# A change to a kernel

A Trainium2 kernel in raw Bass. Each change is traced through the code before it is run; then its result is given, and at the end why.

## The inputs

From the reference program:

~~~python
kernel_name = 'mk_adaln_ffn_d2_seqx_r4_a8d78d'
~~~

The reference program's inputs, by name, type and shape:

~~~text
x: float32 [8, 512, 256]
itok_B_0_3: int32 [8]
itok_B_0_8: int32 [8]
L0_cond_lora_A: float32 [4, 16, 256]
L0_cond_lora_B: float32 [4, 256, 16]
L0_cond_lang_embed: float32 [4, 256]
L0_ffn_clip_x: float32 [1]
L0_ffn_clip_down: float32 [1]
L0_ffn_w_gate: float32 [704, 256]
L0_ffn_w_up: float32 [704, 256]
L0_ffn_w_down: float32 [256, 704]
L1_cond_W1: float32 [10, 256, 64]
L1_cond_b1: float32 [10, 64]
L1_cond_W2: float32 [10, 64, 256]
L1_cond_b2: float32 [10, 256]
L1_cond_gamma: float32 [10, 256]
L1_cond_beta: float32 [10, 256]
L1_ffn_Wr: float32 [256, 9]
L1_ffn_Wg: float32 [9, 256, 704]
L1_ffn_Wu: float32 [9, 256, 704]
L1_ffn_Wd: float32 [9, 704, 256]
~~~

## The kernel

This version passes the check below. Parts that the changes do not touch are left out, as marked.

~~~python
from contextlib import ExitStack
import concourse.bass as bass
from concourse import mybir
P = 128
T = 4096
H = 256
I = 704
NB = 8
E = 9
REG = T + P
TILES = T * 2 // P + E - 1
DUMMY = E * REG
ROWS = DUMMY + P
PAY = 260
EW = 4 * I + 6 * H
# ... lines 16 to 22 left out
AX = mybir.AxisListType.X
# ... lines 24 to 30 left out
class Queues:
# ... lines 32 to 42 left out
    def put(self, eng, name, waits, build, by=1):
        self.wait(eng, [w for w in waits if w is not None])
        if name is None:
            self.lists[eng].append(build)
            return None
        if name not in self.sems:
            self.sems[name] = self.ctx.enter_context(self.nc.semaphore("s_" + name))
            self.count[name] = 0
        self.count[name] += by
        s = self.sems[name]
        self.lists[eng].append(lambda e: build(e).then_inc(s, by))
        return (name, self.count[name])
# ... lines 55 to 61 stand in the diff
        put, dma = q.put, q.dma
        Xs = nc.dram_tensor("rows", (ROWS, PAY), F32, kind="Internal").ap()
        big = ctx.enter_context(nc.sbuf_tensor("big", [P, E * EW], F32))
        small = ctx.enter_context(nc.sbuf_tensor("small", [P, 14000], F32))
        ps = ctx.enter_context(nc.psum_tensor("ps", [P, 8, 512], F32))
        psf = ps[:, :, :].rearrange("p a b -> p (a b)")
        bigf = big[:, :]
        bigh = bigf.bitcast(F16)
        def carve(base, at, shape, dt=F32):
            n = 1
            for s in shape:
                n *= s
            words = n if dt not in (BF16, F16) else (n + 1) // 2
            v = base[:, at[0]:at[0] + words]
            at[0] += words
            if dt != F32:
                v = v.bitcast(dt)
            if dt in (BF16, F16):
                v = v[:, 0:n]
            if len(shape) == 2:
                v = v.rearrange("p (a b) -> p a b", a=shape[0])
            if len(shape) == 3:
                v = v.rearrange("p (a b c) -> p a b c", a=shape[0], b=shape[1])
            return v
        a = [0]
        ident = carve(small, a, [P])
        onesf = carve(small, a, [P])
# ... lines 89 to 104 left out
        ids = carve(small, a, [16], I32)
        cl = carve(small, a, [2])
        sig = carve(small, a, [2])
        sc = carve(small, a, [16])
# ... lines 109 to 116 left out
        WrS = carve(small, a, [2, E])
# ... lines 118 to 127 left out
        xsc = carve(small, a, [8])
        spread = carve(small, a, [P])
        identh = carve(small, a, [P], F16)
        row5 = carve(small, a, [1])
        common = a[0] = a[0] + -a[0] % 8
# ... lines 133 to 139 stand in the diff
        wgT = carve(small, a, [2, 6 * P], BF16)
# ... lines 141 to 151 stand in the diff
        hq = carve(big, a7, [2, 6, 256], BF16)
# ... lines 153 to 159 stand in the diff
        vpe = carve(small, a, [2, 2])
# ... lines 161 to 167 stand in the diff
        exd = carve(small, a, [4])
        poh = carve(small, a, [8 * E])
        m1, k1, m2, k2, ws, rws = [carve(small, a, [4]) for _ in range(6)]
        pk = carve(small, a, [8])
        OH = carve(small, a, [2, 36], BF16)
# ... lines 173 to 179 stand in the diff
        GE = carve(small, a, [TILES, E])
        GA = carve(small, a, [TILES, E])
        tt9 = [carve(small, a, [E]) for _ in range(7)]
        t72 = [carve(small, a, [TILES]) for _ in range(3)]
# ... lines 184 to 186 left out
        U = [carve(small, a, [TILES]) for _ in range(3)]
# ... lines 188 to 191 left out
        xsT = [carve(small, a, [4, P], F16) for _ in range(2)]
# ... lines 193 to 224 left out
        k0 = put("pool", "const", [], lambda e: e.memset(ident, 0.0))
# ... lines 226 to 230 left out
        k0 = put("pool", "const", [], lambda e: e.memset(padT, 0.0))
# ... lines 232 to 248 left out
        k0 = put("pool", "const", [k0], lambda e: e.iota(padT[:, 259:260].bitcast(I32), [[0, 1]], base=T,
                 channel_multiplier=1))
        kid = put("pool", "const", [k0], lambda e: e.tensor_copy(identb, ident))
        kidh = put("pool", "const", [], lambda e: e.tensor_copy(identh, ident))
        for z in (wgT, wuT):
            kz = put("dve", "edge", [], lambda e, z=z: e.memset(z[:, :, I:6 * P], 0.0))
        put("dve", "edge", [], lambda e: e.memset(stg[64:128, 5, :], 1.0))
        kedge = put("dve", "edge", [], lambda e: e.memset(stu[64:128, 5, :], 1.0))
        hl = {}
# ... lines 258 to 270 left out
        def half_load(n, eng="sp"):
            k, j = divmod(n, 3)
            v, nm = slot_in(n), f"hp{n}" if n < AHEAD else f"hl{j if k < E - 1 else 3}"
            def load(e):
# ... lines 275 to 277 left out
                s_ = q.sems[nm]
                v3 = v.rearrange("p (c n) -> p c n", c=6)
                e.dma_start(v3[:, 0:5, :], Wd[x_, 0:640].rearrange("a (c p) n -> p (a c) n", p=P)).then_inc(s_, 16)
                e.dma_start(v3[0:64, 5, :], Wd[x_, 640:704].rearrange("a p n -> p (a n)")).then_inc(s_, 16)
                return e.dma_start(v3[64:128, 5, :], Wd[x_, 640:704].rearrange("a p n -> p (a n)"))
            if j == 2:
                if nm not in q.sems:
                    q.sems[nm] = ctx.enter_context(nc.semaphore("s_" + nm))
# ... lines 286 to 295 left out
        def expert(e, eng, k):
            if (eng, k) not in held:
                held[eng, k] = e.value_load(permI[0:1, k:k + 1], min_val=0, max_val=E - 1)
            return held[eng, k]
        def half_sum(n, waits=()):
            m = put("act", "hsum", [hl["in", n], *waits], lambda e: e.activation(
                halves_out(n)[0], slot_in(n), ACT.Square, accum_out=col(wsum, n)))
            hl["sum", n] = put("act", "hsum", [m], lambda e: e.activation(col(wsb, n), col(wsum, n), ACT.Copy))
# ... lines 304 to 310 stand in the diff
            m = put("dve", name, [m], lambda e: e.tensor_scalar(un, un, 2.0 ** -100, 2.0 ** -14, ALU.max, ALU.mult))
            return put("dve", name, [m], lambda e: e.reciprocal(scl, un))
        def half_scale(n):
            un = col(wun, n)
            m = put("dve", "hsc", [hl["top", n]], lambda e: e.tensor_scalar(
                un.bitcast(I32), top(n).bitcast(I32), 1, EXPO, ALU.logical_shift_right, ALU.bitwise_and))
            m = put("dve", "hsc", [m], lambda e: e.tensor_scalar(un, un, 2.0 ** -113, 2.0 ** 49, ALU.max, ALU.mult))
            hl["sc", n] = m = put("dve", "hsc", [m], lambda e: e.reciprocal(col(wsc, n), un))
# ... lines 319 to 323 left out
        def half_lo(n, part=(0, 1)):
# ... lines 325 to 327 left out
            hl["lo" if part[-1] else "lo0", n] = m = put("dve", "hlo", [hl["hi", n]], lambda e: e.scalar_tensor_tensor(
                lo[:, a_:b_], slot_in(n)[:, a_:b_], col(wsc, n), hi[:, a_:b_], ALU.mult, ALU.subtract))
            if n % 3 == 2 and part[-1] == 1:
                hl["lo", n] = put("dve", "hlo", [m], lambda e: e.tensor_copy(lo[64:128, 5 * H:6 * H], hi[64:128, 5 * H:6 * H]))
        def unscale(n):
            k, j = divmod(n, 3)
            src = col(wun if j == 2 else wunx, n)
            t0 = -(-16 * k // 3)
            hl["U", n] = put("dve", "U", [hl["sc", n], hl.get(("x", n)), hl.get(("U", n - 3)), tk["one_of"]], lambda e: e.scalar_tensor_tensor(
# ... lines 337 to 342 stand in the diff
        lx = []
        cdone = [None] * NB
        tdone = [None] * NB
        def load_x(b, waits):
            lx.append(dma("sp", f"xin{b % 2}", waits, lambda e: e.dma_start(
                xin[:, b % 2], xT[:, :, 512 * b:512 * b + 512].rearrange("c p n -> p c n"))))
        lora = []
        def load_lora(b):
            def three(e):
                v = e.value_load(ids[0:1, b:b + 1], min_val=0, max_val=3)
                s = q.sems[f"lora{b}"]
                e.dma_start(AT[:, b:b + 1, :], loraA[bass.ds(v, 1)].rearrange("a p k -> p a k")).then_inc(s, 16)
                e.dma_start(BT[0:16, b:b + 1, :], loraB[bass.ds(v, 1)].rearrange("a r d -> r a d")).then_inc(s, 16)
                return e.dma_start(embS[:, b:b + 1, :], emb[bass.ds(v, 1)].rearrange("a p k -> p a k"))
            q.sems[f"lora{b}"] = ctx.enter_context(nc.semaphore(f"s_lora{b}"))
# ... lines 358 to 370 left out
        lg = load_w("wg", stg, wg)
        load_lora(0)
        load_lora(1)
        load_x(1, [])
        lu = load_w("wu", stu, wu)
        project(0)
# ... lines 377 to 382 stand in the diff
        dma("sp", "clip", [], lambda e: e.dma_start(cl[:, 0:1], clips[0].partition_broadcast(P)))
        lcl = dma("sp", "clip", [], lambda e: e.dma_start(cl[:, 1:2], clips[1].partition_broadcast(P)))
        def quant_w(j, st, n, qb, landed, free):
            m = put("dve", "wq", [landed, kedge], lambda e: e.tensor_reduce(swg[:, j, 0:n], st, AX, ALU.max,
# ... lines 387 to 389 left out
            m = put("dve", "wq", [m], lambda e: e.reciprocal(rwg[:, j, 0:n], swg[:, j, 0:n]))
# ... lines 391 to 396 left out
        ev = {}
# ... lines 398 to 420 left out
        def expand(b):
# ... lines 422 to 426 left out
            for k in range(2):
                cdone[b] = put("act", "cT", [pc[b], lora[b]], lambda e, b=b, k=k: e.activation(
                    cT[:, b, 512 * k:512 * k + 512], ps[:, 2 + 2 * (b % 2) + k, :], ACT.Identity,
                    bias=embS[:, b, k:k + 1]))
# ... lines 431 to 436 left out
        for i in range(2, NB + 1):
            if i < NB:
                project(i)
            if i == 3:
                quant(2)
            kmx = expand(i - 1)
# ... lines 443 to 458 stand in the diff
            return put("dve", "sc", [m], lambda e: e.reciprocal(sc[:, col + 1:col + 2], sc[:, col:col + 1]))
        kx = scale(0, mx, kmx, 0)
        for j in range(2):
            kcs = put("dve", "cs", [kx], lambda e, j=j: e.tensor_scalar(cs[:, j, :], swg[:, j, :], sc[:, 0:1], None, ALU.mult))
        S = 16
        first_done = [pc[NB - 1], tdone[NB - 1], cdone[NB - 1]]
        tk = {}
        def mk(kind, s):
# ... lines 467 to 480 stand in the diff
            if name not in q.sems:
                q.sems[name] = ctx.enter_context(nc.semaphore("s_" + name))
                q.count[name] = 0
            q.count[name] += 80
            tk["par", b] = dma("sp", name, [*(first_done if b < 3 else []), mk("aff", 2 * b - 5)], params)
        def load_xk(s):
            tk["xk", s] = dma("sp", f"xk{s % 2}", [*(first_done if s < 2 else []), mk("x1T", s - 2)], lambda e: e.dma_start(
                xk[:, s % 2, :].rearrange("p (c n) -> p c n", c=2),
# ... lines 489 to 493 left out
        xqd, gu_use = {}, {}
        sil, prod, freeu = {}, {}, {}
        def quant_x(b):
            m = put("act", "xm", [kx, cdone[b]], lambda e: e.activation(cT[:, b, :], cT[:, b, :], ACT.Copy, bias=MAGIC,
                                                                       scale=sc[:, 1:2]))
            m = put("dve", "xq", [m, gu_use.get(b - 2)], lambda e: e.tensor_scalar(
                xq[:, b % 2, :], cT[:, b, :], MAGIC + 127.0, MAGIC, ALU.min, ALU.subtract))
# ... lines 501 to 512 stand in the diff
                                lambda e, j=j, k=k, wT=wT, w=w, s=s, b=b, c=c: e.matmul(
                                    ps[0:w, 4 * j + s, :], wT[:, k, P * c:P * c + w],
                                    xq[:, b % 2, 512 * k:512 * k + 512], start=(k == 0), stop=(k == 1)))
                gu_use[b] = m
                sil[n] = put("act", "sil", [m, kcs, prod.get(n - 4)], lambda e, w=w, s=s, c=c: e.activation(
                    sgb[0:w, s, :], ps[0:w, s, :], ACT.Silu, scale=cs[0:w, 0, c:c + 1]))
                if c in (0, 2, 4):
                    freeu[n] = k = put("act", "ub", [m, kcs, prod.get(n - 4)], lambda e, s=s, c=c, n_=n // 2: e.activation(
# ... lines 521 to 530 left out
                if b == NB - 1 and c == 4:
# ... lines 532 to 534 left out
            for c0, c1, o in ((0, 6, b),) if b < NB - 1 else ((4, 6, NB),):
                khm = put("dve", "hmx", [prod[n - 1], pooled], lambda e, b=b, c0=c0, c1=c1, o=o: e.tensor_reduce(
                    hmx[:, o:o + 1], hB[:, b, c0:c1], AXY, ALU.max, apply_absolute_value=True))
# ... lines 538 to 543 stand in the diff
            tk["hy", s] = put("act", "hy", [kh], lambda e: e.activation(v, v, ACT.Copy, bias=MAGIC, scale=sc[:, 3:4]))
            if s >= EARLY:
                tk["hu", s] = put("act", "hy", [tk["hy", s], mk("pd", s - 2), kneg, *l0], lambda e: e.activation(
                    hq[:, s % 2], v, ACT.Relu, bias=negm))
# ... lines 548 to 557 left out
        def st_down(s):
            for k in range(2):
                for c in range(6):
                    w = CW[c]
                    tk["pd", s] = put("pe", "pd", [*l0, mk("hq", s), mk("x1T", s - 2)], lambda e, k=k, c=c, w=w: e.matmul(
                        ps[:, s % 2, 256 * k:256 * k + 256], wdT[0:w, c, P * k:P * k + P], hq[0:w, s % 2, c, :],
                        start=(c == 0), stop=(c == 5)))
        def st_x1T(s):
            for k in range(2):
# ... lines 567 to 582 stand in the diff
                out[256 * s:256 * s + 256, :].rearrange("(t p) n -> p t n", p=P), v.rearrange("p (t n) -> p t n", t=2)))
        def st_hd(s):
# ... lines 585 to 607 stand in the diff
            tk["rstd", s] = put("pool", "rstd", [m, mk("aff", s - 2)], lambda e: e.tensor_tensor(
                rstd[:, r, :], vpe[:, r, :], mhalf, ALU.pow))
            tk["id", s] = put("pool", "id", [*scattered_rows(b - 4)], lambda e: e.iota(
# ... lines 611 to 617 stand in the diff
            for t in range(2):
                tk["aff", s] = put("dve", "aff", [tk["rstd", s], tk["g", s], tk["bsc", b]], lambda e, t=t: e.scalar_tensor_tensor(
                    pv[:, t, 0:H], pv[:, t, 0:H], rstd[:, r, t:t + 1], bS[:, b % 3, :], ALU.mult, ALU.add))
# ... lines 621 to 644 stand in the diff
            return put("dve", name, waits, lambda e: e.tensor_tensor(o, i0, i1, op))
        def red(name, waits, o, i0, op):
# ... lines 647 to 664 stand in the diff
            m = tt("rt", [m], Eq, L2, bc(m2), ALU.is_equal)
            m = tt("rt", [m], Eq, Eq, D4, ALU.mult)
            m = red("rt", [m], k2, Eq, ALU.max)
            mo2 = tt("rt", [m], oh2, D4, bc(k2), ALU.is_equal)
            o3 = OH[:, b % 2, :].rearrange("p (t n) -> p t n", t=4)
            tk["oh", b] = tt("rt", [mo2, mk("rk", b - 2)], o3, oh1, oh2, ALU.add)
        def st_rank(b):
            oh = OH[:, b % 2, :]
# ... lines 673 to 679 stand in the diff
            tk["place", b] = tt("rt", [tk["rk", b], k0, mk("route", b - 1)], pos,
                                ps[:, 6, 128:164].rearrange("p (t n) -> p t n", t=4),
                                base.rearrange("p (a n) -> p a n", a=1).to_broadcast([P, 4, E]), ALU.add)
            tk["pos", b] = tt("rt", [tk["place", b]], base, ps[:, 6, 192:201], base, ALU.add)
        def st_route2(b):
            pv = pay[b % 4]
# ... lines 686 to 694 left out
            tk["route", b] = put("dve", "rt", [m4], lambda e: e.tensor_copy(pv[:, :, 258], pk[:, 0:4]))
        def st_scatter(b, half):
            for t in range(2 * half, 2 * half + 2):
                for k in range(2):
                    tk["sc", b, t] = dma("pool", f"sc{b % 4}{t}", [tk["route", b], tk["aff", 2 * b + half], tk["id", 2 * b + half]], lambda e, t=t, k=k:
                        e.indirect_dma_start(out=Xs[:, :], out_offset=bass.IndirectOffsetOnAxis(
                            ap=posI[b % 4][:, k, t:t + 1], axis=0), in_=pay[b % 4][:, t, :], in_offset=None))
                scattered.append(tk["sc", b, t])
        scattered = []
        kgb = None
        for r, v in enumerate((gam, bet)):
            kgb = dma("sp", "gb", l0, lambda e, r=r, v=v: e.dma_start(gb[0:80, r, :], v.rearrange("a (u n) -> (a u) n", n=32)))
# ... lines 707 to 717 stand in the diff
                "p (n a) -> p n a", a=1).to_broadcast([P, E, E])
        def st_perm():
            m = tt("pm", [tk["pos", 5]], key, base, RB, ALU.subtract)
            m = put("dve", "pm", [m], lambda e: e.scalar_tensor_tensor(key, key, 16.0, D4[:, 0, :], ALU.mult, ALU.add))
            m = tt("pm", [m], cmp9, bc9(key, True), bc9(key, False), ALU.is_gt)
            m = red("pm", [m], key, cmp9, ALU.add)
# ... lines 724 to 727 left out
        def st_first():
            m = put("dve", "pm", [tk["perm"]], lambda e: e.tensor_scalar(row5, perm[:, 0:1], float(REG), None, ALU.mult))
            m = put("dve", "pm", [m], lambda e: e.tensor_scalar(rowF[:, 0:SOLO], io72[:, 0:SOLO], 128.0, row5, ALU.mult, ALU.add))
            put("dve", "pm", [m], lambda e: e.tensor_copy(rowI[:, 0:SOLO], rowF[:, 0:SOLO]))
            tk["first"] = put("dve", "pm", [m], lambda e: e.tensor_scalar(slotF[:, 0:SOLO], rowF[:, 0:SOLO], pcol, None, ALU.add))
        def cond(i):
# ... lines 734 to 758 stand in the diff
                scale_beta(i // 2 - 1)
            if 0 <= rb < NB:
# ... lines 761 to 770 stand in the diff
                load_xk(i)
            at(2, st_xst)
            scattered.clear()
            b = (i - 5) // 2 + 3
            if i >= 5 and i % 2 == 1 and 3 <= b < NB:
                load_l1(b)
        last = NB - 1
        cnt, nt, cum, step9, one9, tmp, nts = tt9
        e72, r72, d72 = t72
        c72 = cum.rearrange("p (a n) -> p a n", a=1).to_broadcast([P, TILES, E])
        a72 = step9.rearrange("p (a n) -> p a n", a=1).to_broadcast([P, TILES, E])
# ... lines 782 to 788 stand in the diff
            m1_ = put("dve", "tb", [], lambda e: e.memset(one9, 1.0))
            m = put("dve", "tb", [m], lambda e: e.tensor_scalar(tmp, cnt, 1.0 / 128, 127.0 / 256, ALU.mult, ALU.add))
            m = put("dve", "tb", [m], lambda e: e.tensor_scalar(nt, tmp, MAGIC, MAGIC, ALU.add, ALU.subtract))
            mp = tt("tb", [tk["perm"]], step9, perm[:, 1:E + 1], perm[:, 0:E], ALU.subtract)
            m = tt("tb", [m], srt9, hot9, bc9(nt, True), ALU.mult)
            m = red("tb", [m], nts, srt9, ALU.add)
# ... lines 795 to 820 left out
        def pads():
            tk["pads"] = []
            for e_ in range(E):
                def padded(e, e_=e_):
                    v = e.value_load(baseI[0:1, e_:e_ + 1], min_val=0, max_val=DUMMY - P)
                    return e.dma_start(Xs[bass.ds(v, P), :], padT)
# ... lines 827 to 833 stand in the diff
        def load_rows(t):
            def rows(e):
                v = e.value_load(rowI[0:1, t:t + 1], min_val=0, max_val=DUMMY)
                return e.dma_start(xs_(t), Xs[bass.ds(v, P), :])
            if t < SOLO:
                lb = 4 if t == 0 else 5
                ready = [tk["first"], tk["hq", S - 1], tk["pd", S - 1]] + [m for b in range(lb - 3, lb + 1) for m in scattered_rows(b)]
            else:
                ready = [tk["rowI"], *tk["rows"]] + ([mk("xlo", t - 5), mk("wc", t - 5)] if t >= SOLO + 5 else [])
            tk["xs", t] = dma("sp", f"xs{t % 5}", ready, rows)
        def x_hi(t):
            tk["xhi", t] = put("act", "xhi", [mk("xs", t), mk("xp", t - 2)], lambda e: e.activation(
                xh_(t)[:, 0, :], xs_(t)[:, 0:H], ACT.Copy))
        def x_lo(t):
            tk["xlo", t] = put("dve", "xlo", [mk("xhi", t), mk("xp", t - 2)], lambda e: e.tensor_tensor(
                xh_(t)[:, 1, :], xs_(t)[:, 0:H], xh_(t)[:, 0, :], ALU.subtract))
# ... lines 850 to 856 stand in the diff
                xsT_(t), psx[:, 0:4 * P].rearrange("p (k n) -> p k n", k=4)))
        off = {}
        def converted(t, j):
            return [hl[w, 3 * k + j] for k in range(E) if -(-16 * k // 3) <= t for w in ("hi", "lo")]
        def proj(t, j, free):
            def first(e):
                off[t] = e.value_load(offI[0:1, t:t + 1], min_val=0, max_val=(E - 1) * 2 * EW)
# ... lines 864 to 870 stand in the diff
                        ps[:, 2 * j + h, 0:352], xsT_(t)[:, 2 * xp + k, :],
                        bigh[:, bass.ds((off[t] if o is None else o) + wp * EW + (2 * j + k) * I + 352 * h, 352)], start=(n == 0), stop=(n == 5)))
            tk[("gate", "up")[j], t] = m
        def unscaled(t, j):
            return [hl["U", 3 * k + j] for k in range(E) if -(-16 * k // 3) <= t] if t >= SOLO else [hl["sc", j], hl.get(("x", j))]
# ... lines 876 to 907 left out
        def side(t):
            x_, w_ = xs_(t), wt_(t)
            put("pool", "wc", [tk["xs", t], mk("add", t - 9)], lambda e: e.tensor_copy(tok_(t), x_[:, 259:260].bitcast(I32)))
            m = put("pool", "wc", [mk("yw", t - 9), tk["first"] if t < SOLO else tk["slotF"]], lambda e: e.tensor_scalar(
                w_[:, 0:1], x_[:, 258:259], slotF[:, t:t + 1], 1.0, ALU.is_equal, ALU.subtract))
            put("pool", "wc", [m], lambda e: e.tensor_scalar(w_[:, 1:2], w_[:, 0:1], x_[:, 257:258], None, ALU.mult))
            tk["wc", t] = put("pool", "wc", [m], lambda e: e.tensor_scalar(w_[:, 2:3], w_[:, 0:1], 1.0, x_[:, 256:257], ALU.add, ALU.mult))
        def weigh(t):
# ... lines 916 to 922 stand in the diff
            if t >= SOLO:
                put("pool", None, [tk["turnI"], mk("add", t - 2)], lambda e: after_turn(e, t))
            tk["add", t] = dma("pool", f"add{t % 2}", [tk["yw", t], *stored, *(tk["pads"] if t >= SOLO else [mk("add", t - 2)])], lambda e: e.indirect_dma_start(
                out=out[:, :], out_offset=bass.IndirectOffsetOnAxis(ap=tok_(t), axis=0),
                in_=yw_(t), in_offset=None, compute_op=ALU.add))
        def after_turn(e, t):
            name, value = tk["add", t - 1]
            v = e.value_load(turnI[0:1, t:t + 1], min_val=0, max_val=E + 1)
            with e.If_ne(e.to_reg(v), 0):
# ... lines 932 to 942 stand in the diff
        half_sum(2)
        half_scale(1)
        half_hi(1)
# ... lines 946 to 952 stand in the diff
        half_lo(1)
        x_lo(0)
        turn_rows(0)
        evac_rows(0)
# ... lines 957 to 963 stand in the diff
        side(0)
        side(1)
# ... lines 966 to 968 left out
        split = {n for n in begin if n < 3 * E - 3}
# ... lines 970 to 1019 left out
        q.wait("sp", [tk["add", TILES - 1], tk["add", TILES - 2], *stored, *tk["pads"]])
        block = ctx.enter_context(nc.Block())
        @block.sync
        def _(e):
# ... lines 1024 to 1026 left out
        def _(e):
# ... lines 1028 to 1030 left out
        def _(e):
# ... lines 1032 to 1034 left out
        def _(e):
# ... lines 1036 to 1038 left out
        def _(e):
            for f in q.lists["pool"]:
                f(e)
def kernel(x, itok_B_0_3, itok_B_0_8, L0_cond_lora_A, L0_cond_lora_B, L0_cond_lang_embed, L0_ffn_clip_x,
           L0_ffn_clip_down, L0_ffn_w_gate, L0_ffn_w_up, L0_ffn_w_down, L1_cond_W1, L1_cond_b1, L1_cond_W2,
           L1_cond_b2, L1_cond_gamma, L1_cond_beta, L1_ffn_Wr, L1_ffn_Wg, L1_ffn_Wu, L1_ffn_Wd):
    import numpy as np
# ... lines 1046 to 1048 left out
    def split(a, k):
        a = np.asarray(a)
        lead, n = a.shape[:-2], a.shape[-1]
# ... lines 1052 to 1058 stand in the diff
        "loraA": split(np.swapaxes(np.asarray(L0_cond_lora_A), 1, 2), 2),
        "loraB": np.swapaxes(np.asarray(L0_cond_lora_B), 1, 2),
        "emb": split(np.asarray(L0_cond_lang_embed).reshape(4, 256, 1), 2),
        "clip_x": np.asarray(L0_ffn_clip_x),
        "clip_down": np.asarray(L0_ffn_clip_down),
        "wg": np.asarray(L0_ffn_w_gate),
        "wu": np.asarray(L0_ffn_w_up),
# ... lines 1066 to 1088 left out
~~~

## The check

Each version is built for the chip and then run in the instruction-level simulator with its race detector on. The run must end, and the outputs must be finite and agree with the reference within bounds. A version can fail by a data race, a semaphore race, a deadlock, NaN or inf, wrong values, a read of memory that it has not written, or a refusal by the build. The simulator fills memory that was never written with NaN and refuses most reads of bytes that still belong to an earlier tile.

## Change 1, to the kernel above

~~~diff
--- before.py
+++ after.py
@@ -55,7 +55,7 @@
     def dma(self, eng, name, waits, build):
         return self.put(eng, name, waits, build, 16)
 def build_program(nc, xT, id0, id1, loraA, loraB, emb, clips, wg, wu, wd, W1, b1, W2, b2, gam, bet,
-                  Wr, Wg, Wu, Wd, out):
+                  LT, Wr, Wg, Wu, Wd, out):
     ctx = ExitStack()
     with ctx:
         q = Queues(nc, ctx)
@@ -133,7 +133,7 @@
         a = [common]
         xin = carve(small, a, [2, 2, 512])
         AT = carve(small, a, [NB, 32])
-        BT = carve(small, a, [NB, H])
+        BT = carve(big, [1400], [NB, H])
         embS = carve(small, a, [NB, 2])
         tT = carve(small, a, [2, 512])
         xq = carve(small, a, [2, 1024], BF16)
@@ -141,11 +141,12 @@
         wuT = carve(small, a, [2, 6 * P], BF16)
         sgb = carve(small, a, [4, 512])
         ub = carve(small, a, [2, 512])
+        stages_end = a[0]
         assert a[0] <= 14000, a
         a = [common]
         W1S = carve(small, a, [3, P])
         b1S = carve(small, a, [3, 1])
-        W2S = carve(small, a, [3, H])
+        W2S = carve(small, a, [3, 2 * (P + E)])
         gS = carve(small, a, [3, H])
         bS = carve(small, a, [3, H])
         a7 = [7 * EW]
@@ -153,7 +154,6 @@
         x1 = carve(big, a7, [3, 512])
         x1T = carve(big, a7, [2, 2, 256])
         assert a7[0] <= 8 * EW
-        xk = carve(small, a, [2, 512])
         hT1 = carve(small, a, [2, 256])
         st6 = carve(small, a, [2, 2, 6])
         mv = carve(small, a, [2, 2, 2])
@@ -161,7 +161,6 @@
         rstd = carve(small, a, [2, 2])
         pay_at = a[0]
         pay = [carve(small, a, [4, PAY]) for _ in range(4)]
-        lnT = carve(small, a, [2, 512])
         Lg, Eq, L2, pos = [carve(small, a, [4, E]) for _ in range(4)]
         ohF = carve(small, a, [8 * E])
         df = carve(small, a, [4])
@@ -173,7 +172,16 @@
         posI = [carve(small, a, [2, 4], I32) for _ in range(4)]
         gb = carve(small, a, [2, 32])
         cmp9, hot9 = [carve(small, a, [E, E]) for _ in range(2)]
+        a[0] = max(a[0], stages_end)
+        xk = carve(small, a, [2, 512])
+        TG = carve(small, a, [NB, P + 2 * E])
+        bWr = carve(small, a, [NB * E])
+        W2G = carve(small, a, [NB * E])
         assert a[0] <= 14000, a
+        al = [0]
+        LTs = carve(big, al, [NB, 134])
+        GT, BW = [carve(big, al, [NB, 2, E]) for _ in range(2)]
+        assert al[0] <= 1400
         a = [common]
         ag = [common]
         hTE = [carve(small, ag, [11, P], F16) for _ in range(2)]
@@ -304,7 +312,7 @@
         def top(n):
             return ps[:, 7 if n < 3 else 5, 0:1]
         def half_top(n):
-            hl["top", n] = put("pe", "htopp", [hl["sum", n], hl.get(("sc", n - 1)), tk["lnT", S - 1] if n == 3 else None], lambda e: e.matmul(
+            hl["top", n] = put("pe", "htopp", [hl["sum", n], hl.get(("sc", n - 1)), tk["relu", S - 1] if n == 0 else tk["lgt", S - 1] if n == 3 else None], lambda e: e.matmul(
                 top(n), onesb, col(wsb, n), start=True, stop=True))
         def pow2(name, waits, top, un, scl):
             m = put("dve", name, waits, lambda e: e.tensor_scalar(un.bitcast(I32), top.bitcast(I32), EXPO, None, ALU.bitwise_and))
@@ -337,6 +345,13 @@
                 U[j][:, t0:TILES], one_of[:, t0:TILES, k], src, U[j][:, t0:TILES], ALU.mult, ALU.add))
         dma("sp", "ids", [], lambda e: e.dma_start(ids[0:1, 0:8], id0))
         lid = dma("sp", "ids", [], lambda e: e.dma_start(ids[0:1, 8:16], id1))
+        for b in range(NB):
+            def across(e, b=b):
+                v = e.value_load(ids[0:1, 8 + b:9 + b], min_val=0, max_val=9)
+                return e.dma_start(LTs[:, b:b + 1, :], LT[bass.ds(v, 1)].rearrange("a p k -> p a k"))
+            llt = dma("pool", "lt", [lid], across)
+        kti = put("pool", "const", [k0], lambda e: e.tensor_copy(
+            TG[:, :, E:E + P], ident.rearrange("p (a n) -> p a n", a=1).to_broadcast([P, NB, P])))
         def load_w(name, dst, src):
             dma("sp", name, [], lambda e: e.dma_start(dst[:, 0:5, :], src[0:640].rearrange("(c p) h -> p c h", p=P)))
             return dma("sp", name, [], lambda e: e.dma_start(dst[0:64, 5, :], src[640:704]))
@@ -377,6 +392,7 @@
         load_lora(2)
         project(1)
         load_lora(3)
+        lwr = dma("sp", "wr", [], lambda e: e.dma_start(WrS, Wr))
         ld = dma("sp", "wd", [], lambda e: e.dma_start(std, wd.rearrange("(c p) i -> p c i", p=P)))
         for b in range(4, NB):
             load_lora(b)
@@ -443,16 +459,38 @@
             if i <= 3:
                 turn(i - 1)
             if i == NB:
-                lwr = dma("sp", "wr", [], lambda e: e.dma_start(WrS, Wr))
                 lpad = dma("sp", "pad", [k0], lambda e: e.dma_start(out[T:T + P, :], padT[:, 0:H]))
                 lpad = dma("sp", "pad", [k0], lambda e: e.dma_start(Xs[DUMMY:DUMMY + P, :], padT))
         ev = ev[2]
+        def gate_cols(k):
+            return TG[:, :, 0:E] if k else TG[:, :, E + P:E + P + E]
+        def per_batch(v):
+            return v.rearrange("p (b n) -> p b n", b=NB)
+        for k in range(2):
+            wr_ = WrS[:, k:k + 1, :].to_broadcast([P, NB, E])
+            for to, at_ in ((GT, 130), (BW, 132)):
+                kgt = put("dve", "rg", [lwr, llt], lambda e, to=to, at_=at_, k=k, wr_=wr_: e.tensor_tensor(
+                    to[:, :, k, :], wr_, LTs[:, :, at_ + k:at_ + k + 1].to_broadcast([P, NB, E]), ALU.mult))
+        for to, bank in ((GT, 6), (BW, 7)):
+            for k in range(2):
+                kcol = put("pe", "rgp", [kgt, ev, k0], lambda e, to=to, bank=bank, k=k: e.matmul(
+                    per_batch(ps[:, bank, 0:NB * E]), onesf, to[:, :, k, :], start=(k == 0), stop=(k == 1)))
+        for k in range(2):
+            kg = put("dve", "rg", [kcol], lambda e, k=k: e.scalar_tensor_tensor(
+                gate_cols(k), per_batch(ps[:, 6, 0:NB * E]), -1.0 / H, GT[:, :, k, :], ALU.mult, ALU.add))
+        kbw = put("dve", "rg", [kcol], lambda e: e.tensor_copy(bWr, ps[:, 7, 0:NB * E]))
+        for b in range(NB):
+            for k in range(2):
+                kw2 = put("pe", "rgp", [kg, kti], lambda e, b=b, k=k: e.matmul(
+                    ps[0:65, 6, P + E * b:P + E * b + E], LTs[:, b, 65 * k:65 * k + 65], gate_cols(k)[:, b, :],
+                    start=(k == 0), stop=(k == 1)))
+        kw2g = put("act", "w2g", [kw2], lambda e: e.activation(W2G[0:65, :], ps[0:65, 6, P:P + NB * E], ACT.Copy))
         ksig = put("act", "sig", [lcl], lambda e: e.activation(sig, cl, ACT.Sigmoid))
         put("act", "table", [k0], lambda e: e.activation(first_silu[:, 0:1], pcol, ACT.Silu))
         def scale(col, parts, mark, n):
             m = put("dve", "sc", [mark], lambda e: e.tensor_reduce(sc[:, col:col + 1], parts, AX, ALU.max))
             m = put("dve", "sc", [m, kid], lambda e: e.tensor_scalar(spread, ident, sc[:, col:col + 1], None, ALU.mult))
-            m = put("pe", "par", [m, k0, ev], lambda e: e.matmul(ps[:, 7, 0:P], onesf, spread, start=True, stop=True))
+            m = put("pe", "par", [m, k0, ev, kbw], lambda e: e.matmul(ps[:, 7, 0:P], onesf, spread, start=True, stop=True))
             m = put("dve", "sc", [m], lambda e: e.tensor_reduce(sc[:, col + 1:col + 2], ps[:, 7, 0:P], AX, ALU.max))
             m = put("dve", "sc", [m, ksig], lambda e: e.tensor_scalar(sc[:, col:col + 1], sc[:, col + 1:col + 2],
                                                                     sig[:, n:n + 1], 1.0 / 127.0, ALU.mult, ALU.mult))
@@ -467,14 +505,18 @@
             return tk[kind, s] if s >= 0 else None
         def scattered_rows(b):
             return [tk["sc", b, t] for t in range(4)] if b >= 0 else []
+        def channels(v):
+            return v.rearrange("p (a n) -> p a n", a=2)[:, :, 0:P]
+        def halves(v):
+            return v.rearrange("p (a n) -> p a n", a=2)
         def load_l1(b):
             def params(e):
                 v = e.value_load(ids[0:1, 8 + b:9 + b], min_val=0, max_val=9)
                 r, s_ = b % 3, q.sems[f"par{b % 3}"]
                 e.dma_start(W1S[:, r:r + 1, :], W1[bass.ds(v, 1)].rearrange("a p k -> p a k")).then_inc(s_, 16)
                 e.dma_start(b1S[0:64, r:r + 1, :], b1[bass.ds(v, 1)].rearrange("a p k -> p a k")).then_inc(s_, 16)
-                e.dma_start(W2S[0:64, r:r + 1, :], W2[bass.ds(v, 1)].rearrange("a p k -> p a k")).then_inc(s_, 16)
-                e.dma_start(W2S[64:65, r, :], b2[bass.ds(v, 1)]).then_inc(s_, 16)
+                e.dma_start(channels(W2S[0:64, r, :]), W2[bass.ds(v, 1)].rearrange("a p (c k) -> p (a c) k", c=2)).then_inc(s_, 16)
+                e.dma_start(channels(W2S[64:65, r, :]), b2[bass.ds(v, 1)].rearrange("a (c k) -> a c k", c=2)).then_inc(s_, 16)
                 e.dma_start(gS[:, r, :], gam[bass.ds(v, 1)].partition_broadcast(P)).then_inc(s_, 16)
                 return e.dma_start(bS[:, r, :], bet[bass.ds(v, 1)].partition_broadcast(P))
             name = f"par{b % 3}"
@@ -501,12 +543,11 @@
             xqd[b] = put("dve", "xq", [m], lambda e: e.tensor_scalar(xq[:, b % 2, :], xq[:, b % 2, :], -128.0, None,
                                                                      ALU.max))
         quant_x(0)
-        kone = put("dve", "one", first_done, lambda e: e.memset(hT1[64:65, :, :], 1.0))
         n = 0
         for b in range(NB):
             for c in range(6):
                 w, s = P, n % 4
-                first = [kz, cdone[NB - 1], ev, tdone[NB - 1], xqd[b]]
+                first = [kz, cdone[NB - 1], ev, tdone[NB - 1], xqd[b], kw2g]
                 for j, wT in enumerate((wgT, wuT)):
                     for k in range(2):
                         m = put("pe", "gu", [*first, (sil if j == 0 else freeu).get(n - 4)],
@@ -538,6 +579,7 @@
         kh = scale(2, hmx, khm, 1)
         ksd = put("dve", "dg", [kh], lambda e: e.tensor_scalar(SD, swg[:, 2, 0:2], sc[:, 2:3], None, ALU.mult))
         l0 = [kh, gu_use[NB - 1], sil[n - 1]]
+        kone = put("dve", "one", l0, lambda e: e.memset(hT1[64:65, :, :], 1.0))
         EARLY = 2
         def st_hy(s):
             v = hB[:, s // 2, :, 256 * (s % 2):256 * (s % 2) + 256]
@@ -567,16 +609,26 @@
                 tk["x1T", s] = put("dve", "x1T", [mk("pd", s), ksd, mk("xk", s), mk("hd", s - 2)], lambda e, k=k: e.scalar_tensor_tensor(
                     x1T[:, s % 2, k, :], ps[:, s % 2, 256 * k:256 * k + 256], SD[:, k:k + 1],
                     xk[:, s % 2, 256 * k:256 * k + 256], ALU.mult, ALU.add))
-        def psY(s):
-            return ps[:, 2 + 2 * (s % 2), :]
+        def psY(s, t):
+            return ps[:, 2 + 2 * (s % 2) + t, :]
+        def psL(s, t):
+            return psY(s, t)[:, P:P + E]
+        def psC(s, t):
+            return channels(psY(s, t)[:, 0:2 * (P + E)])
         def st_px(s):
+            b = s // 2
             for t in range(2):
                 for k in range(2):
-                    tk["px", s] = put("pe", "px", [tk["x1T", s], mk("g", s - 2)], lambda e, t=t, k=k: e.matmul(
-                        psY(s)[:, 256 * t + P * k:256 * t + P * k + P], x1T[:, s % 2, k, P * t:P * t + P], ident,
-                        start=(t == 0 and k == 0), stop=True, skip_group_check=True))
+                    tk["px", s] = put("pe", "px", [tk["x1T", s], mk("lgt", s - 2), kg, kti, tk["xun"]], lambda e, t=t, k=k: e.matmul(
+                        psY(s, t)[:, P * k:P * k + P + E], x1T[:, s % 2, k, P * t:P * t + P],
+                        TG[:, b, 0:P + E] if k else TG[:, b, E:2 * E + P],
+                        start=(k == 0), stop=True, skip_group_check=True))
         def st_x1(s):
-            tk["x1", s] = put("act", "x1", [mk("px", s), mk("xst", s - 3)], lambda e: e.activation(x1[:, s % 3, :], psY(s), ACT.Copy))
+            o = 2 + 2 * (s % 2)
+            both = ps[:, o:o + 2, 0:2 * (P + E)]
+            tk["x1", s] = put("act", "x1", [mk("px", s), mk("xst", s - 3)], lambda e: e.activation(
+                x1[:, s % 3, :].rearrange("p (t a n) -> p t a n", t=2, a=2),
+                both.rearrange("p t (a n) -> p t a n", a=2)[:, :, :, 0:P], ACT.Copy))
         def st_xst(s):
             v = x1[:, s % 3, :]
             tk["xst", s] = dma("sp", f"xst{s % 3}", [tk["x1", s]], lambda e: e.dma_start(
@@ -585,23 +637,23 @@
             b = s // 2
             for k in range(2):
                 tk["hd", s] = put("pe", "hd", [mk("x1T", s), mk("par", b), mk("relu", s - 1)], lambda e, k=k: e.matmul(
-                    ps[0:64, 3, 0:256], W1S[:, b % 3, 64 * k:64 * k + 64], x1T[:, s % 2, k, :],
+                    ps[0:64, 7, 0:256], W1S[:, b % 3, 64 * k:64 * k + 64], x1T[:, s % 2, k, :],
                     start=(k == 0), stop=(k == 1)))
         def st_relu(s):
             b = s // 2
             tk["relu", s] = put("act", "relu", [tk["hd", s], mk("par", b), mk("ad", s - 2)], lambda e: e.activation(
-                hT1[0:64, s % 2, :], ps[0:64, 3, 0:256], ACT.Relu, bias=b1S[0:64, b % 3, :]))
+                hT1[0:64, s % 2, :], ps[0:64, 7, 0:256], ACT.Relu, bias=b1S[0:64, b % 3, :]))
         def st_ad(s):
             b = s // 2
             for t in range(2):
-                tk["ad", s] = put("pe", "ad", [tk["relu", s], tk["x1", s], kone, mk("par", b)], lambda e, t=t: e.matmul(
-                    psY(s)[:, 256 * t:256 * t + 256], hT1[0:65, s % 2, P * t:P * t + P], W2S[0:65, b % 3, :],
+                tk["ad", s] = put("pe", "ad", [tk["relu", s], tk["x1", s], kone, mk("par", b), tk["w2s", b]], lambda e, t=t: e.matmul(
+                    psY(s, t)[:, 0:H + E], hT1[0:65, s % 2, P * t:P * t + P], W2S[0:65, b % 3, 0:H + E],
                     start=False, stop=True, skip_group_check=True))
         def st_ln(s):
             b, r = s // 2, s % 2
             pv = pay[b % 4][:, 2 * r:2 * r + 2, :]
             for t in range(2):
-                m = put("dve", "bn", [tk["ad", s], mk("g", s - 2)], lambda e, t=t: e.bn_stats(st6[:, r, t, :], psY(s)[:, 256 * t:256 * t + 256]))
+                m = put("dve", "bn", [tk["ad", s], mk("g", s - 2)], lambda e, t=t: e.bn_stats(st6[:, r, t, :], psC(s, t)))
             for t in range(2):
                 m2 = put("dve", "bn", [m], lambda e, t=t: e.bn_aggr(mv[:, r, t, :], st6[:, r, t, :]))
             m = put("dve", "bn", [m2, tk["xun"], mk("rstd", s - 2)], lambda e: e.tensor_scalar(vpe[:, r, :], mv[:, r, :, 1], 1e-5, xsc[:, 5:6], ALU.add, ALU.mult))
@@ -611,7 +663,7 @@
                 pv[:, :, 259:260].bitcast(I32), [[P, 2], [0, 1]], base=256 * s, channel_multiplier=1))
             for t in range(2):
                 tk["g", s] = put("dve", "g", [m2, mk("par", b), *scattered_rows(b - 4)], lambda e, t=t: e.scalar_tensor_tensor(
-                    pv[:, t, 0:H], psY(s)[:, 256 * t:256 * t + 256], mv[:, r, t, 0:1], gS[:, b % 3, :], ALU.subtract, ALU.mult))
+                    halves(pv[:, t, 0:H]), psC(s, t), mv[:, r, t, 0:1], halves(gS[:, b % 3, :]), ALU.subtract, ALU.mult))
         def st_aff(s):
             b, r = s // 2, s % 2
             pv = pay[b % 4][:, 2 * r:2 * r + 2, :]
@@ -621,24 +673,14 @@
         def scale_beta(b):
             v = bS[:, b % 3, :]
             tk["bsc", b] = put("act", "bsc", [tk["par", b], tk["xun"]], lambda e: e.activation(v, v, ACT.Copy, scale=xsc[:, 3:4]))
-        def st_pl(s):
-            b, r = s // 2, s % 2
-            pv = pay[b % 4][:, 2 * r:2 * r + 2, :]
-            for t in range(2):
-                for k in range(2):
-                    m = put("pe", "pl", [tk["aff", s], mk("lnT", s - 1)], lambda e, t=t, k=k: e.transpose(
-                        ps[:, 5, 256 * k + P * t:256 * k + P * t + P], pv[:, t, P * k:P * k + P], ident))
-            tk["pl", s] = m
-        def st_lnT(s):
-            tk["lnT", s] = put("act", "lnT", [mk("pl", s), mk("lg", s - 2)], lambda e: e.activation(lnT[:, s % 2, :], ps[:, 5, :], ACT.Copy))
         def st_logit(s):
             b, r = s // 2, s % 2
             for t in range(2):
-                o = 16 * (2 * r + t)
-                for k in range(2):
-                    tk["lg", s] = put("pe", "lg", [tk["lnT", s], lwr, mk("L", b - 1), mk("pos", b - 1) if r else None], lambda e, t=t, k=k, o=o: e.matmul(
-                        ps[:, 6, o:o + E], lnT[:, r, 256 * k + P * t:256 * k + P * t + P], WrS[:, k, :],
-                        start=(k == 0), stop=(k == 1)))
+                tk["lgt", s] = put("dve", "lgt", [tk["rstd", s], kbws, mk("L2", b - 1)], lambda e, t=t: e.scalar_tensor_tensor(
+                    Lg[:, 2 * r + t, :], psL(s, t), rstd[:, r, t:t + 1], bWr[:, E * b:E * b + E], ALU.mult, ALU.add))
+        def adapter_gate(b):
+            tk["w2s", b] = put("act", "w2s", [tk["par", b], kw2g, mk("ad", 2 * b - 5)], lambda e: e.activation(
+                W2S[0:65, b % 3, P:P + E], W2G[0:65, E * b:E * b + E], ACT.Copy))
         def bc(v):
             return v.rearrange("p (t a) -> p t a", a=1).to_broadcast([P, 4, E])
         def tt(name, waits, o, i0, i1, op):
@@ -647,18 +689,13 @@
             return put("dve", name, waits, lambda e: e.tensor_reduce(o, i0, AX, op))
         oh1, oh2 = [ohF[:, 36 * k:36 * k + 36].rearrange("p (t n) -> p t n", t=4) for k in range(2)]
         posIf = [v.rearrange("p k t -> p (k t)") for v in posI]
-        def st_L(b):
-            lv = ps[:, 6, 0:64].rearrange("p (t n) -> p t n", t=4)[:, :, 0:E]
-            tk["L", b] = put("dve", "rt", [tk["lg", 2 * b + 1], mk("route", b - 1), mk("ex", b - 1)], lambda e:
-                             e.tensor_copy(Lg, lv))
         def st_route(b):
-            m = tk["L", b]
-            m = mm = red("rt", [m], m1, Lg, ALU.max)
+            m = mm = red("rt", [tk["lgt", 2 * b + 1]], m1, Lg, ALU.max)
             m = tt("rt", [m], Eq, Lg, bc(m1), ALU.is_equal)
             m = tt("rt", [m], Eq, Eq, D4, ALU.mult)
             m = red("rt", [m], k1, Eq, ALU.max)
             m = tt("rt", [m], oh1, D4, bc(k1), ALU.is_equal)
-            m = put("dve", "rt", [m], lambda e: e.scalar_tensor_tensor(L2, oh1, -3.0e38, Lg, ALU.mult, ALU.add))
+            m = tk["L2", b] = put("dve", "rt", [m], lambda e: e.scalar_tensor_tensor(L2, oh1, -3.0e38, Lg, ALU.mult, ALU.add))
             m = red("rt", [m], m2, L2, ALU.max)
             md = tt("rt", [m, mk("ex", b - 1)], df, m2, m1, ALU.subtract)
             tk["ex", b] = put("act", "ex", [md, mk("route", b - 1)], lambda e: e.activation(exd, df, ACT.Exp, scale=xsc[:, 4:5]))
@@ -673,7 +710,7 @@
             for t in range(5):
                 o = 9 * t if t < 4 else 64
                 for u in range(min(t + 1, 4)):
-                    tk["rk", b] = put("pe", "rk", [tk["oh", b], mk("pos", b - 1)], lambda e, t=t, u=u, o=o: e.matmul(
+                    tk["rk", b] = put("pe", "rk", [tk["oh", b], mk("pos", b - 1), tk["xun"]], lambda e, t=t, u=u, o=o: e.matmul(
                         ps[:, 6, 128 + o:128 + o + 9], tri if u == t else onesb, oh[:, 9 * u:9 * u + 9],
                         start=(u == 0), stop=(u == min(t, 3))))
         def st_pos(b):
@@ -707,11 +744,12 @@
         m = put("dve", "xb", [kgb], lambda e: e.tensor_reduce(xsc[0:80, 0:2], gb[0:80], AX, ALU.max, apply_absolute_value=True))
         m = put("dve", "xb", [m], lambda e: e.scalar_tensor_tensor(xsc[0:80, 2:3], xsc[0:80, 0:1], 16.0, xsc[0:80, 1:2], ALU.mult, ALU.max))
         m = put("dve", "xb", [m], lambda e: e.tensor_scalar(spread[0:80, 0:80], ident[0:80, 0:80], xsc[0:80, 2:3], None, ALU.mult))
-        m = put("pe", "xbp", [m, *l0], lambda e: e.matmul(ps[:, 7, 0:80], onesf[0:80, :], spread[0:80, 0:80], start=True, stop=True))
-        m = put("dve", "xb", [m], lambda e: e.tensor_reduce(xsc[:, 6:7], ps[:, 7, 0:80], AX, ALU.max))
+        m = put("pe", "xbp", [m, *l0], lambda e: e.matmul(ps[:, 6, 0:80], onesf[0:80, :], spread[0:80, 0:80], start=True, stop=True))
+        m = put("dve", "xb", [m], lambda e: e.tensor_reduce(xsc[:, 6:7], ps[:, 6, 0:80], AX, ALU.max))
         m = put("dve", "xb", [m], lambda e: e.tensor_scalar(xsc[:, 4:5].bitcast(I32), xsc[:, 6:7].bitcast(I32), EXPO, None, ALU.bitwise_and))
         m = put("dve", "xb", [m], lambda e: e.tensor_scalar(xsc[:, 4:5], xsc[:, 4:5], 2.0 ** -60, 2.0 ** -13, ALU.max, ALU.mult))
-        put("dve", "xb", [m], lambda e: e.reciprocal(xsc[:, 3:4], xsc[:, 4:5]))
+        m3 = put("dve", "xb", [m], lambda e: e.reciprocal(xsc[:, 3:4], xsc[:, 4:5]))
+        kbws = put("dve", "xb", [kbw, m3], lambda e: e.tensor_scalar(bWr, bWr, xsc[:, 3:4], None, ALU.mult))
         tk["xun"] = put("dve", "xb", [m], lambda e: e.tensor_tensor(xsc[:, 5:6], xsc[:, 4:5], xsc[:, 4:5], ALU.mult))
         def bc9(v, inner):
             return v.rearrange("p (a n) -> p a n", a=1).to_broadcast([P, E, E]) if inner else v.rearrange(
@@ -734,25 +772,25 @@
             def at(lag, f):
                 if 0 <= i - lag < S:
                     f(i - lag)
-            rb, odd = divmod(i - 6, 2)
+            rb, odd = divmod(i - 5, 2)
             for b in range(NB - 1):
                 for half in range(2):
-                    if i == 2 * b + 8 + half:
+                    if i == 2 * b + 7 + half:
                         st_scatter(b, half)
+            at(4, st_logit)
             at(4, st_aff)
             at(2, st_x1T)
             at(1, st_hq)
-            if 0 <= rb < NB:
-                (st_pos if odd else st_L)(rb)
-            at(4, st_pl)
+            if 0 <= rb < NB and odd:
+                st_pos(rb)
             at(2, st_px)
             at(2, st_hd)
-            at(4, st_lnT)
             at(2, st_x1)
             at(2, st_relu)
             at(1, st_down)
             at(2, st_ad)
-            at(4, st_logit)
+            if i % 2 == 1 and i < 2 * NB:
+                adapter_gate(i // 2)
             at(0, st_hy)
             at(3, st_ln)
             if i % 2 == 0 and 2 <= i < 2 * NB + 2:
@@ -761,10 +799,10 @@
                 (st_route2 if odd else st_route)(rb)
                 if not odd:
                     st_rank(rb)
-            if i == 17:
+            if i == 16:
                 st_perm()
                 st_first()
-            if i == 2 * NB + 5:
+            if i == 2 * NB + 4:
                 st_scatter(NB - 1, 0)
                 st_scatter(NB - 1, 1)
             if 2 <= i < S:
@@ -782,7 +820,7 @@
         i72 = io72.rearrange("p (t a) -> p t a", a=1).to_broadcast([P, TILES, E])
         rest = slice(SOLO, TILES)
         def table_counts():
-            cond_done = [tk["route", last], tk["lg", S - 1], tk["rk", last], tk["ex", last], tk["lnT", S - 1],
+            cond_done = [tk["route", last], tk["lgt", S - 1], tk["rk", last], tk["ex", last],
                          tk["aff", S - 1], tk["ad", S - 1]]
             m = tt("tb", cond_done, cnt, base, RB, ALU.subtract)
             tk["baseI"] = put("dve", "tb", [], lambda e: e.tensor_copy(baseI, base))
@@ -827,7 +865,7 @@
                 tk["pads"].append(dma("sp", f"pad{e_ % 2}", [tk["baseI"]], padded))
             tk["pads"] = [lpad, *tk["pads"][-2:]]
             tk["rows"] = [*tk["pads"], *scattered_rows(last), *scattered_rows(last - 1), *scattered_rows(last - 2), *scattered_rows(last - 3)]
-        for i in range(18):
+        for i in range(17):
             cond(i)
         xs_, xh_, xsT_, hid_, hh_, hTE_ = early(xse, xs), early(xhe, xh), early(xsTe, xsT), early(hide, hid), early(hhe, hh), early(hTEe, hTE)
         yw_, wt_, tok_, hc_of = early(yw_e, yw), early(wte, wt), early(toke, tok), early(hce, hc)
@@ -850,7 +888,7 @@
         psx = ps[:, 4, :].bitcast(F16)
         def turn_rows(t):
             for k in range(4):
-                tk["xp", t] = put("pe", "xp", [mk("xlo", t), mk("xhi", t), kidh, mk("xsT", t - 1), tk["g", S - 1]], lambda e, k=k: e.transpose(
+                tk["xp", t] = put("pe", "xp", [mk("xlo", t), mk("xhi", t), kidh, mk("xsT", t - 1), tk["lgt", S - 1]], lambda e, k=k: e.transpose(
                     psx[:, P * k:P * k + P], xh_(t)[:, k // 2, P * (k % 2):P * (k % 2) + P], identh))
         def evac_rows(t):
             tk["xsT", t] = put("dve", "xsT", [mk("xp", t), mk("up", t - 2)], lambda e: e.tensor_copy(
@@ -864,7 +902,7 @@
             if j == 0 and t >= SOLO:
                 put("pe", None, [tk["offI"]], first)
             o = 0 if t < SOLO else None
-            start = [tk["x1T", S - 1], tk["g", S - 2], tk["relu", S - 1]] if t == 0 else []
+            start = [tk["x1T", S - 1], tk["lgt", S - 2], tk["relu", S - 1]] if t == 0 else []
             for h in range(2):
                 for n, (k, xp, wp) in enumerate([(k, *c) for k in range(2) for c in ((0, 0), (0, 1), (1, 0))]):
                     m = put("pe", ("gate", "up")[j], [tk["xsT", t], free, *start, *converted(t, j)], lambda e, h=h, k=k, xp=xp, wp=wp, n=n: e.matmul(
@@ -916,7 +954,6 @@
             w_ = wt_(t)
             tk["w", t] = put("pool", "w", [tk["wc", t], mk("hsc2", t)], lambda e: e.tensor_scalar(
                 w_[:, 3:4], w_[:, 2:3], w_[:, 1:2], hc_of(t)[:, 1:2], ALU.subtract, ALU.mult))
-        stored = [tk["xst", s] for s in range(S - 3, S)]
         def finish(t):
             tk["yw", t] = put("dve", "yw", [mk("w", t), tk["dn", t], mk("add", t - 3), *unscaled(t, 2)], lambda e: e.tensor_scalar(
                 yw_(t), ps[:, 7, 0:H], wt_(t)[:, 3:4], factor(t, 2), ALU.mult, ALU.mult))
@@ -932,11 +969,12 @@
                 e.wait_ge(q.sems[name], value)
         for n in range(AHEAD):
             half_load(n)
-        cond(18)
+        cond(17)
+        stored = [tk["xst", s] for s in range(S - 3, S)]
         for n in range(2):
             half_sum(n, [tk["hq", S - 1]])
+        cond(18)
         half_top(0)
-        cond(19)
         half_scale(0)
         half_hi(0)
         half_top(1)
@@ -946,7 +984,7 @@
         half_top(2)
         load_rows(0)
         half_lo(0)
-        cond(20)
+        cond(19)
         half_scale(2)
         half_hi(2)
         x_hi(0)
@@ -957,7 +995,7 @@
         for t in range(1, SOLO):
             load_rows(t)
         half_lo(2)
-        cond(21)
+        cond(20)
         put("act", "table", [tk["ex", last]], lambda e: e.activation(first_silu[:, 1:2], pcol, ACT.Silu))
         x_hi(1)
         x_lo(1)
@@ -1052,7 +1090,11 @@
         a = a.reshape(*lead, k, 128, n)
         return np.ascontiguousarray(np.swapaxes(a, -3, -2)).reshape(*lead, 128, k * n)
     xf = np.asarray(x).reshape(4096, 256)
+    w2b = np.concatenate([np.asarray(L1_cond_W2), np.asarray(L1_cond_b2)[:, None, :]], axis=1)
+    across = [np.swapaxes(w2b, 1, 2), np.asarray(L1_cond_gamma)[:, :, None], np.asarray(L1_cond_beta)[:, :, None]]
+    across = [split(a, 2) for a in across]
     ins = {
+        "LT": np.concatenate(across, axis=2),
         "xT": np.ascontiguousarray(xf.T).reshape(2, 128, 4096),
         "id0": np.asarray(itok_B_0_3).reshape(1, 8),
         "id1": np.asarray(itok_B_0_8).reshape(1, 8),
~~~

### Trace

1. The hunks, in order.
- Signature: `LT` is added after `bet`.
- `BT` moves from `small` to `big` words 1400 to 3448. `stages_end` is recorded.
- `W2S` goes from 256 to 274 words a slot. `xk` moves behind `stages_end`; `lnT` goes; `TG`, `bWr`, `W2G` are added; `LTs`, `GT`, `BW` sit in `big` 0 to 1400.
- `half_top` gets new waits. `LT` loads on pool (semaphore `lt`), and `kti` is added.
- `lwr` is issued earlier. A gate preparation block uses banks 6 and 7. `par` waits `kbw`.
- `load_l1` writes W2 and b2 strided. `kone` moves after `l0`; gu waits `kw2g`.
- `psY` takes one bank per (s, t), banks 2 to 5. `hd` and `relu` move to bank 7; `px`, `x1`, `ad`, `ln` are reshaped.
- `st_pl`, `st_lnT`, `st_L` are removed. `st_logit` becomes a DVE operation, and `adapter_gate` is added.
- xbp moves to bank 6; `kbws` is added. The `cond` schedule is one shorter, and tail waits and the place of `stored` change.
- The host builds `LT`.

2. Host and layout. `w2b` is [n,65,256]; swapped and split it gives 128 x 130, and gamma and beta add 2 + 2, total 134. `LTs[:, b, 65*k:65*k+65]` and columns 130+k and 132+k match. The `big` carve is 8·134 + 2·144 = 1360, within 1400. The call of `build_program` is left out; whether it passes `LT` by name cannot be read.

3. Does the smaller stage layout expose stage buffers to early parameter loads? These loads wait only `first_done`, so they run during gu. After `common`: xin 2048, AT 256, embS 16, tT 1024, so `xq` starts at 3344. W1S 384 + b1S 3 + W2S 822 + gS 768 + bS 768 = 2745, below 3344. `hT1` ends at 3257, and its memset now waits `l0`. `xk`, loaded equally early, is behind `stages_end` = common + 8976. No live gu buffer is overwritten. `TG`, `bWr` and `W2G` start later still, so they survive gu. The old stage total was 11024, the new end about common + 11312; `common` is mostly left out, so the 14000 assertion cannot be formed.

4. `BT` and `LTs` in `big`: who else lives there? The carves of the other early `big` tiles are left out. The last read of `LTs` is `kw2`, before gu, and `W2G` holds the result. This stays a residual doubt.

5. Load of `LT`. Eight DMAs share `lt`, and `kgt` waits `llt`, the full 128, which only all eight can reach. `ids` is covered by `lid`. `kti` waits `k0` for `ident`. `WrS` is covered by `lwr`.

6. Preparation block. `kcol` writes banks 6 and 7 after `ev`. `kg` and `kbw` read them after `kcol`. `kw2` writes bank 6 only after `kg`; the ACT copy waits `kw2`. `par` in bank 7 waits `kbw`, and gu waits `kw2g`. Each start/stop pair in `kw2` is closed before the next clears the bank's bits. No collision.

7. Arithmetic. `TG` is [gate1 | ident | gate0]. `px` k=0 fills columns 0..136 with ident and gate0; k=1 fills 128..264 with gate1 and ident. The Trainium skill's PSUM page says a matmul without `first_mm` adds where the bit is set and overwrites where it is clear. So 128..136 sum both halves and 137..264 are overwritten. `ad` adds `W2S[0:65, b%3, 0:H + E]`, laid out channels, gate, channels over the same 265 columns. `channels` takes 0..127 and 137..264. The logit is `rstd`·(y·(gW − mean(gW))) + beta·W, which equals the old product. `rstd` carries 1/`xsc[4]` through `vpe`, and `kbws` scales `bWr` by its reciprocal, so the scales agree. Only rounding changes.

8. New operand shapes. `x1` reads `[P,2,2,128]` from two banks, which is partition plus three dims. `g` reads one PSUM tensor and one SBUF tensor, allowed on VectorE. `bn_stats` now takes a [P,2,128] strided input with a six-word output; the Trainium skill does not say how its builder treats that, so some doubt stays.

9. `W2S` slot reuse. For b=3, `params` waits `aff` 1, which follows `ad` 1, the last reader of slot 0. `adapter_gate(3)` at i=7 waits `par` 3 (issued at i=5), `kw2g` and `ad` 1. For b=0, i=1 precedes the first `ad` at i=2; b=7 falls at i=15, before `ad` 14 at i=16. `ad` waits `w2s`, so row 64 and the gate columns are written first.

10. PSUM reuse of 2 to 5. `px(s)` now waits `lgt(s-2)`, not `g(s-2)`; can `g` still be reading? `px(s)` waits `x1T[s]`, queued on DVE in the same `cond` after `st_aff(s-2)`, and `aff` waits `g(s-2)`. That wait holds the queue, so `g` is complete. The copy `x1(s-2)` precedes `ad`, then `bn`, `rstd`, `lgt`. In the tail, `turn_rows(0)` waits `xlo(0)`, queued after `aff(15)` of `cond(19)`; `half_top(3)` waits `sc` 2, also after it.

11. Banks 6 and 7. First `hd` waits `x1T`, which waits `ksd`, hence `kh` and the last read of `par`. `half_top(0)` waits `relu` 15, and `relu` 15 is emitted in `cond(17)`. xbp in bank 6 waits `l0`; `rk` waits `xun`, after the reduce. Closed.

12. `Lg` and `rstd` hazards. `lgt(2b)` at i=2b+4 waits `L2(b-1)`, the last printed `Lg` reader in `st_route`. `rstd(s+2)` overwrites what `lgt(s)` reads, but `px(s+2)` waits `lgt(s)`, and `ad`, `bn`, `vpe` lead from there to `rstd(s+2)`. The dropped `route`/`ex` waits of `st_L`: every step of `st_route` after the first waits an `rt` count above all earlier ones; `df` still waits `ex`.

13. Schedule. Route b at i=2b+5 uses `lgt(2b+1)`, emitted earlier in that `cond`. Pos and route2 come at 2b+6, scatter at 2b+7 and 2b+8, with `aff(2b+1)` at 2b+5. The last scatter is at i=20, behind route2(7). `st_perm` at 16 follows pos(5). Calls reach `cond(20)`, so nothing is dropped. `load_rows(0)` needs scatter 4 (i=15, 16), and later rows scatter 5 (17, 18). `stored` follows `cond(17)`, which emits `xst` 15. `half_load` now precedes `cond(17)`; its waits are left out, but printed `hq` 15 and `pd` 15 exist after `cond(16)`. No printed wait points at a later instruction on its own queue.

14. Weighing. No printed line gives a certain fault. Residual doubts are the 14000 assertion, the `bn_stats` view, occupancy of `big` 0 to 3448, and left-out waits and the call. The riskiest new access is the `px` overwrite of banks still read by `g`, closed by `aff` waiting `tk["g", s]` before `x1T` on the same queue. The forecast is that the version passes.

Verdict before the run: it passes the check (chance of passing: 73 in 100).

### Result

The version passed the check. It also gave the right result on a Trainium2 chip.

## Why change 1 passed

A near version failed with a data race:

~~~text
RaceCondition: Single-core race (core 0)
WRITE(small) without proper synchronization with prior op WRITE(small) that updates s_xk1 to 16, but this WRITE only waited on s_xk1 >= 0. The prior op is SDMA packets on HWDGE queue of SP (qSPDynamicHW) engines 0,1,2,3,4,5,6,7,8,9,10,11,12,13,14,15 (#63 on engine 0).
Prior Instruction I-325 :  SP DMACopy out=[dt.float32@small_set+5713:[[14000, 128], [256, 2], [1, 256]]] in=[dt.float32@in_xT_set+256:[[4096, 128], [524288, 2], [1, 256]]] queue=qSPDynamicHW mode=Copy oob_is_err=True cce_op=AluOpType.bypass single_packet=False ant_dge_precooked=True  update:S[s_xk1]+=16
[cut]
~~~

From that version to this one (the hunks that bear on the fault; 4 others are left out):

~~~diff
--- before.py
+++ after.py
@@ -155,5 +155,4 @@
         x1T = carve(big, a7, [2, 2, 256])
         assert a7[0] <= 8 * EW
-        xk = carve(small, a, [2, 512])
         hT1 = carve(small, a, [2, 256])
         st6 = carve(small, a, [2, 2, 6])
@@ -175,4 +174,5 @@
         cmp9, hot9 = [carve(small, a, [E, E]) for _ in range(2)]
         a[0] = max(a[0], stages_end)
+        xk = carve(small, a, [2, 512])
         TG = carve(small, a, [NB, P + 2 * E])
         bWr = carve(small, a, [NB * E])
~~~

The easiest break was `xk`. The first two `load_xk` DMAs wait only for `first_done`, so they may land while the gate and up matmuls still use `xq`. Moving `BT` to `big` pulls `xq` down 2048 words, to `common` + 3344 (2048 + 256 + 16 + 1024). This version carves `xk` after `a[0] = max(a[0], stages_end)`, so no stage buffer shares its words.

The near version carved `xk` right after the parameter tiles, at `common` + 2745. Its slot 1 starts at `common` + 3257. The message puts I-325's output at word 5713, so `common` is likely 2456. Slot 1 was then words 5713 to 6224, and `xq` began at 5800. The text cuts off the second write; it is likely a write of `xq` slot 0 in `quant_x`, which has no wait on `s_xk1`, matching "only waited on s_xk1 >= 0".

The kernel before the change was protected by `BT` in `small`: `xq` stood at `common` + 5392, while `xk` ended at `common` + 3715.

The rule, from the message: a write and a DMA's write over the same words must be ordered: the write after that DMA's completion, as by a wait for its semaphore, either direct or through another engine that has waited for it, or the DMA issued only after the write is known complete. The DMA page of the Trainium skill agrees that landed data is shown only by the full increment.

The trace in hindsight. The forecast was right. Step 3 decided it: it set the early loads against `xq` at `common` + 3344 and found `xk` behind `stages_end`. Step 14 names the `px` overwrite as the riskiest access instead; the near version's run points to the `xk` placement. Steps 2, 3, 4, 8 and 13 left doubts. The pass settles the build (the 14000 assertion and the `bn_stats` view), the sharing of `big` words 0 to 3448 in that run, and the left-out waits and call. With `common` likely 2456, the last carve ends at 2456 + 11312 = 13768, under 14000.

To carry over. When a buffer leaves an overlaid region, recompute the start of every later tile there and compare it with the second overlay's tiles whose DMA loads wait only for an early stage.
